# A change to a kernel

A Trainium2 kernel in Tile for eight cores. Each change is traced through the code before it is run; then its result is given, and at the end why.

## The inputs

From the reference program:

~~~python
kernel_name = 'mk_adj_resnorm_d2_adj_512_10e2f9'
_drawn_inputs = setup_float32
def setup_float32(seed: int = 0):
    np.random.seed(seed)
    _w = jnp.asarray
    def _rec_inputs():
        import jax
        import jax.numpy as jnp
        _gk = jax.random.key(0)
        x = -0.0005207 + 1.001 * jax.random.normal(jax.random.fold_in(_gk, 1), (16, 1024, 512), jnp.float32)
        _w = (1.0 + jnp.arange(1024, dtype=jnp.float32)) ** -0.5
        _w = _w / _w.mean()
        _pij = jnp.clip(0.015625 * _w[:, None] * _w[None, :], 0.0, 1.0)
        _a = jax.random.uniform(jax.random.fold_in(_gk, 2), (16, 1024, 1024)) < _pij
        _a = jnp.logical_or(_a, jnp.eye(1024, dtype=bool))
        _af = _a.astype(jnp.float32)
        adj = _af
        return x, adj
    x, adj = _rec_inputs()
    def _L0_gnn_setup():
        import jax, jax.numpy as jnp
        import numpy as np
        N = 4096
        F_IN = 512
        UNITS = 64
        HEADS = 8
        NEG_BIG = -10000000000.0
        key = jax.random.key(0)
        ks = jax.random.split(key, 7)
        X = jax.random.normal(ks[0], (1, N, F_IN), dtype=jnp.float32)
        A = (jax.random.uniform(ks[1], (1, N, N)) < 0.008).astype(jnp.float32)
        A = jnp.maximum(A, jnp.eye(N, dtype=jnp.float32)[None])
        glorot = lambda k, shp: jax.random.uniform(k, shp, jnp.float32, -1.0, 1.0) * jnp.sqrt(6.0 / (shp[-2] + shp[-1]))
        W = glorot(ks[2], (HEADS, F_IN, UNITS))
        b = jnp.zeros((HEADS, UNITS), dtype=jnp.float32)
        a_self = glorot(ks[3], (HEADS, UNITS, 1))[..., 0]
        a_neigh = glorot(ks[4], (HEADS, UNITS, 1))[..., 0]
        return {'X': X, 'A': A, 'W': W, 'b': b, 'a_self': a_self, 'a_neigh': a_neigh}
    _L0_gnn_all = _L0_gnn_setup()
    _L0_gnn_in = {k: v for k, v in _L0_gnn_all.items() if k in ('W', 'b', 'a_self', 'a_neigh', )}
    del _L0_gnn_all
    def _L1_gnn_setup():
        import jax, jax.numpy as jnp
        import numpy as np
        EPS = 1e-06
        key = jax.random.key(0)
        k1, k2, k3 = jax.random.split(key, 3)
        B, N, F, O = (8, 4096, 512, 512)
        x = jax.random.normal(k1, (B, N, F), dtype=jnp.float32)
        adj = jax.random.uniform(k2, (B, N, N), dtype=jnp.float32)
        W = jax.random.normal(k3, (O, 2 * F), dtype=jnp.float32) * (1.0 / np.sqrt(2 * F))
        return {'x': x, 'adj': adj, 'W': W}
    _L1_gnn_all = _L1_gnn_setup()
    _L1_gnn_in = {k: v for k, v in _L1_gnn_all.items() if k in ('W', )}
    del _L1_gnn_all
    return {
        "x": x,
        "adj": adj,
        "L0_gnn_W": _L0_gnn_in["W"],
        "L0_gnn_b": _L0_gnn_in["b"],
        "L0_gnn_a_self": _L0_gnn_in["a_self"],
        "L0_gnn_a_neigh": _L0_gnn_in["a_neigh"],
        "L1_gnn_W": _L1_gnn_in["W"],
    }
def setup_float32(seed=0):
    import zlib
    import numpy as np
    out = dict(_drawn_inputs(seed))
    spreads = {'L0_gnn_b': (0.0, 0.1)}
    factors = {}
    for name, (base, spread) in spreads.items():
        noise = np.random.default_rng([zlib.crc32(name.encode()), seed]).standard_normal(out[name].shape)
        drawn = base * np.exp(spread * noise) if base else spread * noise
        out[name] = jnp.asarray(drawn.astype(out[name].dtype))
    for name, factor in factors.items():
        out[name] = (out[name] * factor).astype(out[name].dtype)
    return out
def setup_inputs():
    return {k: jnp.asarray(v).astype(jnp.bfloat16) for k, v in setup_float32(0).items()}
~~~

## The kernel

This version passes the check below.

~~~python
from concourse import mybir, bass
from concourse.libnrt import PhysicalAddress, get_dma_mask_from_physical, logical_to_physical_core_id
from concourse.masks import make_identity
bf16 = mybir.dt.bfloat16
f32 = mybir.dt.float32
ALU = mybir.AluOpType
AF = mybir.ActivationFunctionType
ENG = mybir.EngineType
N, F, H, U = 1024, 512, 8, 64
NT, KT = N // 128, F // 128
NG = 2
TYPES = {0: "DMDMDMDM", 1: "DMDMDMDM"}
POOL = {"D": (0,), "M": (0, 1)}
ORDER = {"D": (1, 2, 3, 0), "M": (2, 3, 0, 1)}
TBUFS = {"D": 5, "M": 7}
BOUND = 50.0
def heads_of(g, kinds):
    return [h for h in range(H) if TYPES[g][h] in kinds]
def merge(main, side, start=0.0, end=1.0):
    n, m = len(main), len(side)
    k = 0
    for i, c in enumerate(main):
        c()
        due = m if end <= start else int(m * min(1.0, max(0.0, ((i + 1) / n - start) / (end - start))) + 1e-9)
        while k < due:
            side[k]()
            k += 1
    while k < m:
        side[k]()
        k += 1
def input_shard_spec():
    c = ("core_a", "core_b", "hbm")
    return {"x": (c, None, None), "adj": (c, None, None)}
def order_after(tc, later, earlier):
    tc.add_manual_dep(later.ins, earlier.ins.name,
                      mybir.DependencyInfo(mybir.DependencyClass.NoSync, mybir.DependencyReason.DATA),
                      reason="first matmul of the bank clears it")
def kernel(tc, ins, outs):
    nc = tc.nc
    x_d, adj_d, out = ins["x"], ins["adj"], outs[0]
    W0_d, b_d, as_d, an_d, W1_d = (ins["L0_gnn_W"], ins["L0_gnn_b"], ins["L0_gnn_a_self"], ins["L0_gnn_a_neigh"],
                                   ins["L1_gnn_W"])
    V, S, G, T_ = nc.vector, nc.scalar, nc.gpsimd, nc.tensor
    recv = nc.dram_tensor("recv", [7, NG * NT, 128, F], bf16)
    r_dram = nc.dram_tensor("r_rows", [NG, H, N], bf16)
    n_dram = nc.dram_tensor("n_rows", [NG, H, N], f32)
    with (
        tc.sbuf_pool(name="const", bufs=1) as cp,
        tc.sbuf_pool(name="big", bufs=1) as bp,
        tc.sbuf_pool(name="work", bufs=2) as wp,
        tc.sbuf_pool(name="small", bufs=4) as sp,
        tc.psum_pool(name="pg", bufs=4) as pg,
        tc.psum_pool(name="po", bufs=4) as po,
    ):
        ident = cp.tile([128, 128], bf16, name="ident")
        make_identity(nc, ident[:])
        ones = cp.tile([128, 128], bf16, name="ones")
        G.memset(ones[:], 1.0)
        eps_t = cp.tile([128, 1], f32, name="eps")
        G.memset(eps_t[:], 1e-5)
        brow = cp.tile([1, H * U], bf16, name="brow")
        a_s = cp.tile([128, 4], bf16, name="a_s")
        a_n = cp.tile([128, 4], bf16, name="a_n")
        ablk = cp.tile([128, 72], bf16, name="ablk")
        W0 = cp.tile([128, KT, H, U], bf16, name="W0")
        x_t = [bp.tile([128, NT, F], bf16, name="x%d" % g) for g in range(NG)]
        def load_x(g, eng):
            for q in range(2):
                eng.dma_start(out=x_t[g][:, 4 * q:4 * q + 4, :],
                              in_=x_d[g, 512 * q:512 * q + 512, :].rearrange("(t p) f -> p t f", p=128))
        a_nat = {}
        def load_a(g, eng):
            for ib in range(NT):
                a_nat[g, ib] = wp.tile([128, N], bf16, name="anat", bufs=10)
                eng.dma_start(out=a_nat[g, ib][:], in_=adj_d[g, ib * 128:ib * 128 + 128, :])
        for kt in range(KT):
            nc.sync.dma_start(out=W0[:, kt, :, :],
                                in_=W0_d[:, kt * 128:kt * 128 + 128, :].rearrange("h p u -> p h u"))
        nc.gpsimd.dma_start(out=a_s[:], in_=as_d[:, :].rearrange("(a b) u -> (b u) a", b=2))
        nc.gpsimd.dma_start(out=a_n[:], in_=an_d[:, :].rearrange("(a b) u -> (b u) a", b=2))
        nc.gpsimd.dma_start(out=brow[:], in_=b_d[:, :].rearrange("(o h) u -> o (h u)", o=1))
        load_x(0, nc.sync)
        load_x(1, nc.sync)
        load_a(0, nc.sync)
        W1n = [wp.tile([128, 2, 2 * F], bf16, name="TD", bufs=5) for _ in range(2)]
        for q in range(2):
            nc.sync.dma_start(out=W1n[q][:],
                              in_=W1_d[256 * q:256 * q + 256, :].rearrange("(t p) f -> p t f", p=128))
        G.memset(ablk[:], 0.0)
        for b in range(2):
            G.tensor_copy(out=ablk[64 * b:64 * b + 64, b:b + 55:18], in_=a_s[64 * b:64 * b + 64, :])
            G.tensor_copy(out=ablk[64 * b:64 * b + 64, 8 + b:8 + b + 55:18], in_=a_n[64 * b:64 * b + 64, :])
        Wa = cp.tile([128, KT, 16], bf16, name="Wa")
        Wl = cp.tile([128, KT, 16], bf16, name="Wl")
        def make_wa():
            W0T = wp.tile([128, 4, F], bf16, name="TD", bufs=5)
            for hp in range(4):
                ps = pg.tile([128, F], bf16, name="g")
                for kt in range(KT):
                    T_.transpose(ps[:, kt * 128:kt * 128 + 128], W0[:, kt, 2 * hp:2 * hp + 2, :], ident[:])
                (S.copy if hp % 2 else V.tensor_copy)(out=W0T[:, hp, :], in_=ps[:])
            ps = pg.tile([128, KT, 16], f32, name="g")
            first = None
            for kt in range(KT):
                for hp in range(4):
                    mm = T_.matmul(ps[:, kt, :], lhsT=W0T[:, hp, kt * 128:kt * 128 + 128],
                                   rhs=ablk[:, 16 * hp:16 * hp + 16], start=first is None, stop=kt == 3 and hp == 3)
                    if first is not None:
                        order_after(tc, mm, first)
                    first = mm
            V.tensor_copy(out=Wa[:], in_=ps[:])
            V.tensor_tensor(out=Wl[:], in0=ps[:], in1=Wa[:], op=ALU.subtract)
        xT, w_, iw_, vv_, r_, AT, fv, R_ = {}, {}, {}, {}, {}, {}, {}, {}
        top = cp.tile([128, NG], f32, name="top")
        def x_transpose(g):
            xT[g] = bp.tile([128, KT, N], bf16, name="xT", bufs=2)
            for q in range(4):
                ps = pg.tile([128, KT, 256], bf16, name="g")
                for it in range(2):
                    for kt in range(KT):
                        T_.transpose(ps[:, kt, it * 128:it * 128 + 128],
                                     x_t[g][:, 2 * q + it, kt * 128:kt * 128 + 128], ident[:])
                (S.copy if q % 2 else V.tensor_copy)(out=xT[g][:, :, 256 * q:256 * q + 256], in_=ps[:])
        def scalars(g):
            ps = pg.tile([128, NT, 16], f32, name="g")
            prev = None
            for it in range(NT):
                for kt in range(KT):
                    mm = T_.matmul(ps[:, it, :], lhsT=xT[g][:, kt, it * 128:it * 128 + 128], rhs=Wa[:, kt, :],
                                   start=prev is None, stop=it == NT - 1 and kt == KT - 1)
                    if prev is not None:
                        order_after(tc, mm, prev)
                    prev = mm
            V.tensor_reduce(out=top[:, g:g + 1], in_=ps[:], axis=mybir.AxisListType.XY, op=ALU.max,
                            apply_absolute_value=True)
            sc = cp.tile([128, NT, 16], f32, name="sc%d" % g)
            V.tensor_scalar(out=sc[:], in0=ps[:], scalar1=BOUND, scalar2=-BOUND, op0=ALU.min, op1=ALU.max)
            r_[g] = cp.tile([128, NT, H], bf16, name="r%d" % g)
            w_[g] = cp.tile([128, NT, H], f32, name="w%d" % g)
            iw_[g] = cp.tile([128, NT, H], f32, name="iw%d" % g)
            vv_[g] = cp.tile([128, NT, H], f32, name="vv%d" % g)
            S.activation(out=r_[g][:], in_=sc[:, :, 0:8], func=AF.Exp, scale=-0.8)
            S.activation(out=w_[g][:], in_=sc[:, :, 8:16], func=AF.Exp, scale=0.8)
            S.activation(out=iw_[g][:], in_=sc[:, :, 8:16], func=AF.Exp, scale=-0.8)
            S.activation(out=vv_[g][:], in_=sc[:, :, 8:16], func=AF.Exp, scale=0.2)
            for h in range(H):
                pass
            V.tensor_tensor(out=vv_[g][:, :, 1:8:2], in0=vv_[g][:, :, 1:8:2], in1=w_[g][:, :, 1:8:2], op=ALU.mult)
        def r_rows(g):
            rr = wp.tile([H, N], bf16, name="rr", bufs=1)
            ps = pg.tile([H, N], bf16, name="g")
            for it in range(NT):
                T_.transpose(ps[:, it * 128:it * 128 + 128], r_[g][:, it, :], ident[:])
            S.copy(out=rr[:], in_=ps[:])
            nc.sync.dma_start(out=r_dram[g], in_=rr[:])
        def load_r(g):
            for h in range(H):
                if TYPES[g][h] != "P":
                    R_[g, h] = wp.tile([128, N], bf16, name="R", bufs=8)
                    nc.sync.dma_start(out=R_[g, h][:], in_=r_dram[g, h:h + 1, :].broadcast_to([128, N]))
        def exact_attention(g):
            sn = cp.tile([128, NT, 16], f32, name="sn")
            fh = cp.tile([128, NT, U], bf16, name="fh")
            with tc.For_i(0, NT, 1) as it:
                ps = pg.tile([128, 16], f32, name="g")
                for kt in range(KT):
                    for Wp in (Wa, Wl):
                        T_.matmul(ps[:], lhsT=xT[g][:, kt, bass.ds(it * 128, 128)], rhs=Wp[:, kt, :],
                                  start=kt == 0 and Wp is Wa, stop=kt == KT - 1 and Wp is Wl)
                V.tensor_copy(out=sn[:, bass.ds(it, 1), :], in_=ps[:].unsqueeze(1))
            for h in range(H):
                nc.sync.dma_start(out=n_dram[g, h].rearrange("(t p) -> p t", p=128), in_=sn[:, :, 8 + h])
            with tc.For_i(0, H, 1) as h:
                with tc.For_i(0, NT, 1) as jt:
                    ps = pg.tile([128, U], f32, name="g")
                    T_.matmul(ps[:], lhsT=ones[0:1, :], rhs=brow[:, bass.ds(h * U, U)], start=True, stop=False)
                    for kt in range(KT):
                        T_.matmul(ps[:], lhsT=xT[g][:, kt, bass.ds(jt * 128, 128)], rhs=W0[:, kt, bass.ds(h, 1), :],
                                  start=False, stop=kt == KT - 1)
                    V.tensor_copy(out=fh[:, bass.ds(jt, 1), :], in_=ps[:].unsqueeze(1))
                nb = wp.tile([128, N], f32, name="TM", bufs=7)
                nc.sync.dma_start(out=nb[:], in_=n_dram[g, bass.ds(h, 1), :].broadcast_to([128, N]))
                with tc.For_i(0, NT, 1) as it:
                    am = wp.tile([128, N], bf16, name="TM", bufs=7)
                    nc.sync.dma_start(out=am[:], in_=adj_d[g, bass.ds(it * 128, 128), :])
                    e = wp.tile([128, N], f32, name="TM", bufs=7)
                    mk = wp.tile([128, N], f32, name="TM", bufs=7)
                    p = wp.tile([128, N], bf16, name="diag")
                    pT = wp.tile([128, NT, 128], bf16, name="diag")
                    one = sp.tile([128, 4], f32, name="one")
                    V.tensor_copy(out=one[:, 0:1].unsqueeze(2), in_=sn[:, bass.ds(it, 1), bass.ds(h, 1)])
                    S.activation(out=e[:], in_=nb[:], func=AF.Identity, bias=one[:, 0:1])
                    V.scalar_tensor_tensor(out=e[:], in0=e[:], scalar=0.2, in1=e[:], op0=ALU.mult, op1=ALU.max)
                    V.tensor_scalar(out=mk[:], in0=am[:], scalar1=1e10, scalar2=-1e10, op0=ALU.mult, op1=ALU.add)
                    V.tensor_tensor(out=e[:], in0=e[:], in1=mk[:], op=ALU.add)
                    V.tensor_reduce(out=one[:, 1:2], in_=e[:], axis=mybir.AxisListType.X, op=ALU.max, negate=True)
                    S.activation(out=p[:], in_=e[:], func=AF.Exp, bias=one[:, 1:2], accum_out=one[:, 2:3])
                    V.reciprocal(out=one[:, 3:4], in_=one[:, 2:3])
                    ps = pg.tile([128, NT, 128], bf16, name="g")
                    for jt in range(NT):
                        T_.transpose(ps[:, jt, :], p[:, jt * 128:jt * 128 + 128], ident[:])
                    V.tensor_copy(out=pT[:], in_=ps[:])
                    ps = pg.tile([128, U], f32, name="g")
                    for jt in range(NT):
                        T_.matmul(ps[:], lhsT=pT[:, jt, :], rhs=fh[:, jt, :], start=jt == 0, stop=jt == NT - 1)
                    hb = sp.tile([128, 1, U], bf16, name="hx", bufs=1)
                    V.tensor_scalar(out=hb[:, 0, :], in0=ps[:], scalar1=one[:, 3:4], scalar2=0.0, op0=ALU.mult,
                                    op1=ALU.max)
                    xs = x_t[g][:, bass.ds(it, 1), bass.ds(h * U, U)]
                    V.tensor_tensor(out=xs, in0=xs, in1=hb[:], op=ALU.add)
        cnt = cp.tile([1, 1], mybir.dt.int32, name="cnt")
        def count_bad():
            bad = cp.tile([128, NG], bf16, name="bad")
            V.tensor_scalar(out=bad[:], in0=top[:], scalar1=BOUND, scalar2=None, op0=ALU.is_gt)
            ps = pg.tile([1, NG], f32, name="g")
            T_.matmul(ps[:], lhsT=ones[:, 0:1], rhs=bad[:], start=True, stop=True)
            tot = cp.tile([1, 1], f32, name="tot")
            V.tensor_reduce(out=tot[:], in_=ps[:], axis=mybir.AxisListType.X, op=ALU.add)
            V.tensor_copy(out=cnt[:], in_=tot[:])
        def guard():
            val = nc.values_load(cnt[0:1, 0:1], min_val=0, max_val=128 * NG)
            with tc.If(val > 0):
                for g in range(NG):
                    exact_attention(g)
                for g in range(NG):
                    V.memset(xT[g][:], 0.0)
                V.memset(brow[:], 0.0)
                V.memset(fv[0][:, :, :, 0:U], 0.0)
        def at_chunks(g):
            AT[g] = bp.tile([128, NT, N], bf16, name="AT%d" % g)
            def tr(ib):
                ps = pg.tile([128, NT, 128], bf16, name="g")
                for jt in range(NT):
                    T_.transpose(ps[:, jt, :], a_nat[g, ib][:, jt * 128:jt * 128 + 128], ident[:])
                (V.tensor_copy if g == 0 and ib % 2 else S.copy)(out=AT[g][:, :, ib * 128:ib * 128 + 128], in_=ps[:])
            return [lambda ib=ib: tr(ib) for ib in range(NT)]
        def feat_chunks(g):
            fv[g] = bp.tile([128, NT, H, U + 1], bf16, name="fv", bufs=2)
            def one(jt):
                V.tensor_copy(out=fv[g][:, jt, :, U:U + 1], in_=vv_[g][:, jt, :].unsqueeze(2))
                ps = pg.tile([128, H, U], f32, name="g")
                T_.matmul(ps[:], lhsT=ones[0:1, :], rhs=brow[:], start=True, stop=False)
                for kt in range(KT):
                    T_.matmul(ps[:], lhsT=xT[g][:, kt, jt * 128:jt * 128 + 128], rhs=W0[:, kt, :, :], start=False,
                              stop=kt == KT - 1)
                V.tensor_tensor(out=fv[g][:, jt, :, 0:U], in0=ps[:],
                                in1=vv_[g][:, jt, :].unsqueeze(2).broadcast_to([128, H, U]), op=ALU.mult)
            return [lambda jt=jt: one(jt) for jt in range(NT)]
        rdeg, deg, uT = {}, {}, {}
        def head_chunks(g, h):
            kind = TYPES[g][h]
            st = {}
            def acc(it, lhsT, rhs, stop):
                b = it // 4
                mm = T_.matmul(st["O"][b][:, it % 4, 0:rhs.shape[-1]], lhsT=lhsT, rhs=rhs, start=b not in st,
                               stop=stop and it % 4 == 3)
                if b in st:
                    order_after(tc, mm, st[b])
                st[b] = mm
            st["T"] = {}
            def make(q):
                Tt = st["T"][q] = wp.tile([128, 2, N], bf16, name="T" + kind, bufs=TBUFS[kind])
                for e in range(2):
                    jt = 2 * q + e
                    if kind == "M":
                        S.activation(out=Tt[:, e, :], in_=R_[g, h][:], func=AF.Relu, bias=-1.0,
                                     scale=iw_[g][:, jt, h:h + 1])
                    else:
                        V.tensor_scalar(out=Tt[:, e, :], in0=R_[g, h][:], scalar1=w_[g][:, jt, h:h + 1],
                                        scalar2=None, op0=ALU.max)
                eng = G if q in POOL[kind] else V
                eng.tensor_tensor(out=Tt[:], in0=Tt[:], in1=AT[g][:, 2 * q:2 * q + 2, :], op=ALU.mult)
            def use(n):
                q = ORDER[kind][n]
                if n == 0:
                    st["O"] = [po.tile([128, 4, U + 1], f32, name="O") for _ in range(2)]
                Tt = st["T"].pop(q)
                for e in range(2):
                    jt = 2 * q + e
                    for it in range(NT):
                        sl = slice(it * 128, it * 128 + 128)
                        if kind != "D":
                            acc(it, AT[g][:, jt, sl], fv[g][:, jt, h, :], False)
                        acc(it, Tt[:, e, sl], fv[g][:, jt, h, :], n == 3 and e == 1)
                if n == 3:
                    O = st["O"]
                    rec = sp.tile([128, NT], f32, name="rec")
                    hb = sp.tile([128, NT, U], bf16, name="hb", bufs=2)
                    for b in range(2):
                        bs = slice(4 * b, 4 * b + 4)
                        V.reciprocal(out=rec[:, bs].unsqueeze(2), in_=O[b][:, :, 64:65])
                        V.scalar_tensor_tensor(out=hb[:, bs, :], in0=O[b][:, :, 0:64], scalar=0.0,
                                               in1=rec[:, bs].unsqueeze(2).broadcast_to([128, 4, U]),
                                               op0=ALU.max, op1=ALU.mult)
                        xs = x_t[g][:, bs, h * U:h * U + U]
                        V.tensor_tensor(out=xs, in0=xs, in1=hb[:, bs, :], op=ALU.add)
            return [lambda q=q: make(q) for q in range(4)], [lambda n=n: use(n) for n in range(4)]
        def degrees(g):
            deg[g] = cp.tile([128, NT], f32, name="deg%d" % g)
            rdeg[g] = cp.tile([128, NT], f32, name="rdeg%d" % g)
            ps = pg.tile([128, NT], f32, name="g")
            prev = None
            for it in range(NT):
                for jt in range(NT):
                    mm = T_.matmul(ps[:, it:it + 1], lhsT=AT[g][:, jt, it * 128:it * 128 + 128], rhs=ones[:, 0:1],
                                   start=prev is None, stop=it == NT - 1 and jt == NT - 1)
                    if prev is not None:
                        order_after(tc, mm, prev)
                    prev = mm
            V.tensor_scalar(out=deg[g][:], in0=ps[:], scalar1=1e-6, scalar2=None, op0=ALU.max)
            V.reciprocal(out=rdeg[g][:], in_=deg[g][:])
        def u_transpose(g, kt):
            if kt == 0:
                uT[g] = bp.tile([128, KT, N], bf16, name="xT", bufs=2)
            ps = pg.tile([128, N], bf16, name="g")
            for it in range(NT):
                T_.transpose(ps[:, it * 128:it * 128 + 128], x_t[g][:, it, kt * 128:kt * 128 + 128], ident[:])
            S.copy(out=uT[g][:, kt, :], in_=ps[:])
        def att_chunks():
            heads = [[head_chunks(g, h) for h in (2 * k, 2 * k + 1)] for g in range(NG) for k in range(KT)]
            chunks = [[], []]
            chunks[0] = list(heads[0][1][0])
            chunks[0].insert(2, heads[0][0][0][0])
            late = None
            for n, (D, M) in enumerate(heads):
                g = n // KT
                for q in range(4):
                    if q < 3:
                        chunks[g].append(D[0][q + 1])
                    elif n + 1 < len(heads):
                        chunks[g].append(heads[n + 1][0][0][0])
                    if n + 1 < len(heads):
                        chunks[g].append(heads[n + 1][1][0][q])
                    chunks[g].append(D[1][q])
                    chunks[g].append(M[1][q])
                    if q == 1 and late:
                        chunks[g].append(late)
                        late = None
                late = lambda g=g, kt=n % KT: u_transpose(g, kt)
                if n % KT == KT - 1:
                    chunks[g].append(late)
                    late = None
            return chunks
        W1T = cp.tile([128, 8, F], bf16, name="W1T")
        def centre_w1():
            sums = cp.tile([128, 8], f32, name="w1s")
            junk = sp.tile([128, F], bf16, name="tt", bufs=3)
            for q in range(2):
                for t in range(2):
                    for hf in range(2):
                        c = 4 * q + 2 * t + hf
                        S.activation(out=junk[:], in_=W1n[q][:, t, hf * F:hf * F + F], func=AF.Copy,
                                     accum_out=sums[:, c:c + 1])
            V.tensor_scalar(out=sums[:], in0=sums[:], scalar1=1.0 / F, scalar2=None, op0=ALU.mult)
            for q in range(2):
                for t in range(2):
                    for hf in range(2):
                        c = 4 * q + 2 * t + hf
                        wsl = W1n[q][:, t, hf * F:hf * F + F]
                        V.tensor_scalar(out=wsl, in0=wsl, scalar1=sums[:, c:c + 1], scalar2=None, op0=ALU.subtract)
        def w1_transpose(q):
            for kt in (2 * q, 2 * q + 1):
                ps = pg.tile([128, F], bf16, name="g")
                for ob in range(4):
                    T_.transpose(ps[:, ob * 128:ob * 128 + 128], W1n[ob // 2][:, ob % 2, kt * 128:kt * 128 + 128], ident[:])
                S.copy(out=W1T[:, kt, :], in_=ps[:])
        def layer1_chunks(g, ot):
            st = {"t1": {}}
            def stats(b):
                if b == 0:
                    st["mv"] = sp.tile([128, NT, 2], f32, name="mv0", bufs=1)
                    for n in ("rs", "sd", "dr", "q", "e1"):
                        st[n] = sp.tile([128, NT], f32, name=n + "0", bufs=1)
                mv = st["mv"]
                bs = slice(4 * b, 4 * b + 4)
                for it in range(4 * b, 4 * b + 4):
                    bt = sp.tile([128, 6], f32, name="st")
                    V.bn_stats(out=bt[:], in_=x_t[g][:, it, :])
                    V.bn_aggr(out=mv[:, it, :], in_=bt[:])
                sd, rs, dr, q, e1 = (st[n][:, bs] for n in ("sd", "rs", "dr", "q", "e1"))
                S.activation(out=sd.unsqueeze(2), in_=mv[:, bs, 1:2], func=AF.Sqrt, bias=eps_t[:])
                V.reciprocal(out=rs, in_=sd)
                V.tensor_tensor(out=dr, in0=deg[g][:, bs], in1=rs, op=ALU.mult)
                V.tensor_tensor(out=q, in0=rdeg[g][:, bs], in1=sd, op=ALU.mult)
                V.tensor_scalar(out=e1.unsqueeze(2), in0=mv[:, bs, 1:2], scalar1=1e-5, scalar2=1e-5, op0=ALU.add,
                                op1=ALU.mult)
                if b == 1:
                    st["y"] = bp.tile([128, NT, F], bf16, name="fv", bufs=2)
            def proj(t, off):
                ps = pg.tile([128, F], f32, name="g")
                for kt in range(KT):
                    T_.matmul(ps[:], lhsT=uT[g][:, kt, t * 128:t * 128 + 128], rhs=W1T[:, off + kt, :],
                              start=kt == 0, stop=kt == KT - 1)
                return ps
            def ymm(jt):
                S.activation(out=st["y"][:, jt, :], in_=proj(jt, KT)[:], func=AF.Copy, scale=st["rs"][:, jt:jt + 1])
            def z1mm(it):
                st["t1"][it] = sp.tile([128, F], bf16, name="t1", bufs=4)
                S.activation(out=st["t1"][it][:], in_=proj(it, 0)[:], func=AF.Copy, scale=st["dr"][:, it:it + 1])
            def zmm(it):
                sl = slice(it * 128, it * 128 + 128)
                ps = pg.tile([128, F], f32, name="g")
                T_.matmul(ps[:], lhsT=ident[:], rhs=st["t1"][it][:], start=True, stop=False)
                for jt in range(NT):
                    T_.matmul(ps[:], lhsT=AT[g][:, jt, sl], rhs=st["y"][:, jt, :], start=False, stop=jt == NT - 1)
                tt = sp.tile([128, F], bf16, name="tt", bufs=3)
                S.activation(out=tt[:], in_=ps[:], func=AF.Relu, scale=st["q"][:, it:it + 1])
                V.tensor_tensor(out=tt[:], in0=tt[:], in1=x_t[g][:, it, :], op=ALU.add)
                bt = sp.tile([128, 6], f32, name="st")
                mv = sp.tile([128, 2], f32, name="mv1")
                V.bn_stats(out=bt[:], in_=tt[:])
                V.bn_aggr(out=mv[:], in_=bt[:])
                rs = sp.tile([128, 1], f32, name="rs1")
                S.activation(out=rs[:], in_=mv[:, 1:2], func=AF.Sqrt, bias=st["e1"][:, it:it + 1])
                V.reciprocal(out=rs[:], in_=rs[:])
                V.tensor_scalar(out=ot[it][:, :], in0=tt[:], scalar1=mv[:, 0:1], scalar2=rs[:], op0=ALU.subtract,
                                op1=ALU.mult)
            z1 = [lambda t=t: z1mm(t) for t in range(NT)]
            z2 = [lambda t=t: zmm(t) for t in range(NT)]
            mixed = z1[:4] + [c for t in range(4) for c in (z2[t], z1[t + 4])] + z2[4:]
            return [lambda: stats(0), lambda: stats(1)] + [lambda t=t: ymm(t) for t in range(NT)] + mixed
        ot = {0: [wp.tile([128, F], bf16, name="ot%d" % i, bufs=1) for i in range(NT)]}
        at0 = at_chunks(0)
        with tc.manual_schedule(engines={ENG.PE, ENG.Activation, ENG.DVE}):
            warm = wp.tile([128, F], bf16, name="rr", bufs=1)
            V.memset(warm[:], 0.0)
            ps = pg.tile([128, F], f32, name="g")
            for _ in range(11):
                T_.matmul(ps[:], lhsT=warm[:, 0:128], rhs=warm[:], start=True, stop=True)
            make_wa()
            x_transpose(0)
            scalars(0)
            f0 = feat_chunks(0)
            f0[0]()
            r_rows(0)
            f0[1]()
            x_transpose(1)
            scalars(1)
            f0[2]()
            r_rows(1)
            count_bad()
            for c in f0[3:4] + at0[:4]:
                c()
        tc.no_sync_barrier()
        guard()
        load_r(0)
        for c in f0[4:5] + at0[4:6] + f0[5:6] + at0[6:] + f0[6:] + [centre_w1]:
            c()
        load_a(1, nc.sync)
        load_r(1)
        att = att_chunks()
        merge(att[0], feat_chunks(1) + [lambda: degrees(0)] + [lambda q=q: w1_transpose(q) for q in range(4)]
              + at_chunks(1) + [lambda: degrees(1)], 0.0, 0.7)
        merge(att[1], layer1_chunks(0, ot[0]), 0.0, 0.75)
        ot1 = [wp.tile([128, 4, F], bf16, name="TD", bufs=5) for _ in range(2)]
        ot[1] = [ot1[i // 4][:, i % 4, :] for i in range(NT)]
        for c in layer1_chunks(1, ot[1]):
            c()
        send(tc, nc, out, recv, ot)
def send(tc, nc, out, recv, ot):
    npc = NG * NT
    tiles = [ot[g][t] for g in range(NG) for t in range(NT)]
    with tc.collective(replica_groups=[list(range(8))], shared_outs=[recv[:, :, :, :]], sems=npc // 2) as cc:
        for arm in tc.SwitchCoreId([ENG.Pool, ENG.SP], n=256):
            r = arm.logical % 8
            base = arm.logical - r
            me = int(arm) % 128
            dst = logical_to_physical_core_id(base, arm.node_id_4, trn_type="TRN2")
            if r:
                pa = PhysicalAddress.from_phys(dst, node_id=arm.node_id_4)
                mask = get_dma_mask_from_physical(me, dst)
                for i in range(npc):
                    cc.remote_dma(recv[r - 1, i], tiles[i][:, :], remote_sem=cc.sems[i // 2], pid=pa.pnc,
                                  routing_id=pa.rid, dma_engine_mask=mask)
            else:
                cc.wait_entry_barrier(synchronizes=[recv[:, :, :, :]])
                n = 0
                for k in range(1, 8):
                    src = logical_to_physical_core_id(base + k, arm.node_id_4, trn_type="TRN2")
                    n += bin(get_dma_mask_from_physical(src, dst)).count("1")
                for i in range(0, npc, 2):
                    for t in (i, i + 1):
                        nc.sync.dma_start(out=out[t // 8, (t % 8) * 128:(t % 8) * 128 + 128, :], in_=tiles[t][:, :])
                    cc.wait_inc(cc.sems[i // 2], 2 * n, acquire=[recv[:, i:i + 2]])
                    for t in (i, i + 1):
                        nc.sync.dma_start(out=out[2 + t // 8:16:2, (t % 8) * 128:(t % 8) * 128 + 128, :],
                                          in_=recv[:, t])
~~~

## The check

Each version is built for the chip and then run in the instruction-level simulator with its race detector on. The run must end, and the outputs must be finite and agree with the reference within bounds. A version can fail by a data race, a semaphore race, a deadlock, NaN or inf, wrong values, a read of memory that it has not written, or a refusal by the build. The simulator fills memory that was never written with NaN and refuses most reads of bytes that still belong to an earlier tile. Tile gives a tile its slot at its first write; tiles of one tag take their slots in the order in which the code first writes them, while other ready work may be reordered; a deadlock over slots is found when the kernel is built.

## Change 1, to the kernel above

~~~diff
--- before.py
+++ after.py
@@ -80,12 +80,13 @@
         nc.gpsimd.dma_start(out=a_n[:], in_=an_d[:, :].rearrange("(a b) u -> (b u) a", b=2))
         nc.gpsimd.dma_start(out=brow[:], in_=b_d[:, :].rearrange("(o h) u -> o (h u)", o=1))
         load_x(0, nc.sync)
+        load_a(0, nc.sync)
         load_x(1, nc.sync)
-        load_a(0, nc.sync)
-        W1n = [wp.tile([128, 2, 2 * F], bf16, name="TD", bufs=5) for _ in range(2)]
-        for q in range(2):
-            nc.sync.dma_start(out=W1n[q][:],
-                              in_=W1_d[256 * q:256 * q + 256, :].rearrange("(t p) f -> p t f", p=128))
+        W1n = []
+        def load_w1():
+            for ob in range(4):
+                W1n.append(wp.tile([128, 2 * F], bf16, name="anat", bufs=10))
+                nc.sync.dma_start(out=W1n[ob][:], in_=W1_d[128 * ob:128 * ob + 128, :])
         G.memset(ablk[:], 0.0)
         for b in range(2):
             G.tensor_copy(out=ablk[64 * b:64 * b + 64, b:b + 55:18], in_=a_s[64 * b:64 * b + 64, :])
@@ -156,7 +157,7 @@
         def load_r(g):
             for h in range(H):
                 if TYPES[g][h] != "P":
-                    R_[g, h] = wp.tile([128, N], bf16, name="R", bufs=8)
+                    R_[g, h] = wp.tile([128, N], bf16, name="R", bufs=7)
                     nc.sync.dma_start(out=R_[g, h][:], in_=r_dram[g, h:h + 1, :].broadcast_to([128, N]))
         def exact_attention(g):
             sn = cp.tile([128, NT, 16], f32, name="sn")
@@ -181,20 +182,20 @@
                 nb = wp.tile([128, N], f32, name="TM", bufs=7)
                 nc.sync.dma_start(out=nb[:], in_=n_dram[g, bass.ds(h, 1), :].broadcast_to([128, N]))
                 with tc.For_i(0, NT, 1) as it:
-                    am = wp.tile([128, N], bf16, name="TM", bufs=7)
+                    am = wp.tile([128, N], bf16, name="diag", bufs=3)
                     nc.sync.dma_start(out=am[:], in_=adj_d[g, bass.ds(it * 128, 128), :])
-                    e = wp.tile([128, N], f32, name="TM", bufs=7)
-                    mk = wp.tile([128, N], f32, name="TM", bufs=7)
-                    p = wp.tile([128, N], bf16, name="diag")
-                    pT = wp.tile([128, NT, 128], bf16, name="diag")
+                    both = bp.tile([128, 2, N], f32, name="fv", bufs=2)
+                    e, mk = both[:, 0, :], both[:, 1, :]
+                    p = wp.tile([128, N], bf16, name="diag", bufs=3)
+                    pT = wp.tile([128, NT, 128], bf16, name="diag", bufs=3)
                     one = sp.tile([128, 4], f32, name="one")
                     V.tensor_copy(out=one[:, 0:1].unsqueeze(2), in_=sn[:, bass.ds(it, 1), bass.ds(h, 1)])
-                    S.activation(out=e[:], in_=nb[:], func=AF.Identity, bias=one[:, 0:1])
-                    V.scalar_tensor_tensor(out=e[:], in0=e[:], scalar=0.2, in1=e[:], op0=ALU.mult, op1=ALU.max)
-                    V.tensor_scalar(out=mk[:], in0=am[:], scalar1=1e10, scalar2=-1e10, op0=ALU.mult, op1=ALU.add)
-                    V.tensor_tensor(out=e[:], in0=e[:], in1=mk[:], op=ALU.add)
-                    V.tensor_reduce(out=one[:, 1:2], in_=e[:], axis=mybir.AxisListType.X, op=ALU.max, negate=True)
-                    S.activation(out=p[:], in_=e[:], func=AF.Exp, bias=one[:, 1:2], accum_out=one[:, 2:3])
+                    S.activation(out=e, in_=nb[:], func=AF.Identity, bias=one[:, 0:1])
+                    V.scalar_tensor_tensor(out=e, in0=e, scalar=0.2, in1=e, op0=ALU.mult, op1=ALU.max)
+                    V.tensor_scalar(out=mk, in0=am[:], scalar1=1e10, scalar2=-1e10, op0=ALU.mult, op1=ALU.add)
+                    V.tensor_tensor(out=e, in0=e, in1=mk, op=ALU.add)
+                    V.tensor_reduce(out=one[:, 1:2], in_=e, axis=mybir.AxisListType.X, op=ALU.max, negate=True)
+                    S.activation(out=p[:], in_=e, func=AF.Exp, bias=one[:, 1:2], accum_out=one[:, 2:3])
                     V.reciprocal(out=one[:, 3:4], in_=one[:, 2:3])
                     ps = pg.tile([128, NT, 128], bf16, name="g")
                     for jt in range(NT):
@@ -319,15 +320,14 @@
         def att_chunks():
             heads = [[head_chunks(g, h) for h in (2 * k, 2 * k + 1)] for g in range(NG) for k in range(KT)]
             chunks = [[], []]
-            chunks[0] = list(heads[0][1][0])
-            chunks[0].insert(2, heads[0][0][0][0])
+            first = [c for q in range(4) for c in (heads[0][1][0][q], heads[0][0][0][q])]
             late = None
             for n, (D, M) in enumerate(heads):
                 g = n // KT
                 for q in range(4):
-                    if q < 3:
+                    if q < 3 and n:
                         chunks[g].append(D[0][q + 1])
-                    elif n + 1 < len(heads):
+                    elif q == 3 and n + 1 < len(heads):
                         chunks[g].append(heads[n + 1][0][0][0])
                     if n + 1 < len(heads):
                         chunks[g].append(heads[n + 1][1][0][q])
@@ -340,7 +340,7 @@
                 if n % KT == KT - 1:
                     chunks[g].append(late)
                     late = None
-            return chunks
+            return first, chunks
         W1T = cp.tile([128, 8, F], bf16, name="W1T")
         def centre_w1():
             sums = cp.tile([128, 8], f32, name="w1s")
@@ -349,20 +349,20 @@
                 for t in range(2):
                     for hf in range(2):
                         c = 4 * q + 2 * t + hf
-                        S.activation(out=junk[:], in_=W1n[q][:, t, hf * F:hf * F + F], func=AF.Copy,
+                        S.activation(out=junk[:], in_=W1n[2 * q + t][:, hf * F:hf * F + F], func=AF.Copy,
                                      accum_out=sums[:, c:c + 1])
             V.tensor_scalar(out=sums[:], in0=sums[:], scalar1=1.0 / F, scalar2=None, op0=ALU.mult)
             for q in range(2):
                 for t in range(2):
                     for hf in range(2):
                         c = 4 * q + 2 * t + hf
-                        wsl = W1n[q][:, t, hf * F:hf * F + F]
+                        wsl = W1n[2 * q + t][:, hf * F:hf * F + F]
                         V.tensor_scalar(out=wsl, in0=wsl, scalar1=sums[:, c:c + 1], scalar2=None, op0=ALU.subtract)
         def w1_transpose(q):
             for kt in (2 * q, 2 * q + 1):
                 ps = pg.tile([128, F], bf16, name="g")
                 for ob in range(4):
-                    T_.transpose(ps[:, ob * 128:ob * 128 + 128], W1n[ob // 2][:, ob % 2, kt * 128:kt * 128 + 128], ident[:])
+                    T_.transpose(ps[:, ob * 128:ob * 128 + 128], W1n[ob][:, kt * 128:kt * 128 + 128], ident[:])
                 S.copy(out=W1T[:, kt, :], in_=ps[:])
         def layer1_chunks(g, ot):
             st = {"t1": {}}
@@ -431,24 +431,34 @@
             x_transpose(0)
             scalars(0)
             f0 = feat_chunks(0)
+            r_rows(0)
+            load_r(0)
             f0[0]()
-            r_rows(0)
+            for c in at0:
+                c()
+            first, att = att_chunks()
+            first[0]()
             f0[1]()
+            first[1]()
+            f0[2]()
+            first[2]()
             x_transpose(1)
+            first[3]()
+            f0[3]()
             scalars(1)
-            f0[2]()
+            first[4]()
             r_rows(1)
+            first[5]()
+            f0[4]()
             count_bad()
-            for c in f0[3:4] + at0[:4]:
+            for c in (first[6], f0[5], first[7], f0[6], f0[7]):
                 c()
         tc.no_sync_barrier()
         guard()
-        load_r(0)
-        for c in f0[4:5] + at0[4:6] + f0[5:6] + at0[6:] + f0[6:] + [centre_w1]:
-            c()
+        load_w1()
+        centre_w1()
         load_a(1, nc.sync)
         load_r(1)
-        att = att_chunks()
         merge(att[0], feat_chunks(1) + [lambda: degrees(0)] + [lambda q=q: w1_transpose(q) for q in range(4)]
               + at_chunks(1) + [lambda: degrees(1)], 0.0, 0.7)
         merge(att[1], layer1_chunks(0, ot[0]), 0.0, 0.75)
~~~

### Trace

1. The hunks in order.
 - Loads: `load_a(0)` moves before `load_x(1)`. W1 becomes four [128,1024] tiles of tag "anat" (10 slots), made in `load_w1`; it leaves tag "TD".
 - `load_r`: tag "R" goes from 8 slots to 7.
 - Guard: `am` moves to "diag" (2 to 3 slots); `e` and `mk` become halves of `both`, tag "fv" of pool `bp`.
 - `att_chunks`: head pair 0's makes become `first`; the `q < 3` arm gets `and n`.
 - `centre_w1`, `w1_transpose`: new indices into `W1n`.
 - Main: `load_r(0)`, all of `at0`, all of `f0` and `first` move inside the manual block, before the guard; `load_w1` and `centre_w1` follow the guard.

2. Loads. "anat" first writes are now a_nat[0,0..7] (8 of 10 slots), W1n[0..3], a_nat[1,0..7]. No slot wait exists for the first eight, so `load_x(1)` behind them is not held. W1n[0], W1n[1] take the two spare slots; W1n[2], W1n[3] take slots freed by `at0`, whose transposes all stand before the guard. Then 4 W1 tiles are live, leaving 6 slots for a_nat[1,0..5]. a_nat[1,6] and a_nat[1,7] need W1n tiles to end.

3. Can that wait close a circle? W1n's last readers are the `w1_transpose` chunks. They need W1n (already loaded), `ident` and a "g" bank. In the side list they are entries 9 to 12, before `at_chunks(1)` at 13 to 20, which are the readers of a_nat[1,*]. `load_r(1)` follows `load_a(1)` in the code; suppose R[1,*] also came only after `w1_transpose(3)`. The first reader of R[1,*] is the M make of heads[4], placed in the n = 3 part of att[0], the last quarter. Side entry 12 is due near 13/22 * 0.7 = 0.41 of att[0]. Nothing before that entry reads R[1,*]. The dependency runs one way.

4. W1 indices. Before, W1n[q][:, t, :] held row 256q + 128t + p. Now W1n[2q+t] holds row 128(2q+t) + p, the same. `W1n[ob // 2][:, ob % 2, ...]` becomes `W1n[ob]`, the same rows. `W1n.append` runs in `load_w1()`, called before `centre_w1()`. Each tile is wholly written by its DMA before the in-place subtract.

5. Tag "R" with 7 slots: R[0,0..6] fill them, and R[0,7] waits on the first release. M's reads of R[0,1] end with first[6], D's reads of R[0,0] with first[7]; both stand inside the manual block. Could the load of R[0,7], waiting for its slot, stop something first[6] needs? Behind it in the code comes only the r_dram[1] store of `r_rows(1)`. The S.copy into rr(1) needs rr(0)'s store, which was issued before `load_r(0)`. No make reads r_dram[1]. `load_x(1)` and `load_a(0)` are ahead. So R[0,7] always gets its slot, and its reader, the make of heads[3], comes after n = 0. R[1,0] then takes the other freed slot, and R[1,1] on follow the later heads' makes.

6. Is r_dram[0] written before `load_r(0)` reads it? `nc.sync.dma_start(out=r_dram[g], in_=rr[:])` precedes it in code by one line. Putting both on one queue orders nothing: the Trainium skill's DMA page says a dependent DMA needs the first one's completion wait. Tile derives that from the write-then-read of the same DRAM range, and there was no full barrier between the pair before either (`no_sync_barrier`).

7. Guard tiles. `both` is 2*1024*4 = 8192 bytes; an fv tile is 8*8*65*2 = 8320, so the slot size stays. Two "fv" slots: fv[0] holds one, `both` takes the other inside the loop and gives it back each trip; fv[1] is first written after the guard. "diag": am, p, pT are three tiles of 2048 bytes in 3 slots. "TM": four M tiles of head 1 are already live across the guard, and only `nb` is added, 5 of 7; with `e`, `mk` and `am` still in TM it would have been 8, which explains their move.

8. Operands: `e` and `mk` are [128,1024] fp32 SBUF views starting at partition 0; each vector instruction keeps its inputs in one quadrant. `e` and `mk` are written in full before any read. Legal.

9. Guard meaning. fv[0] is now complete for all eight jt before the guard, and `V.memset(fv[0][:, :, :, 0:U], 0.0)` covers all of them; the denominator column U stays. fv[1] is still computed later from the zeroed xT and brow. `count_bad` still follows `scalars(1)`, so both columns of `top` exist.

10. Chunk list, n = 0. `first` is M0,D0,M1,D1,M2,D2,M3,D3. In chunks, q = 0..2 add no D make, q = 3 adds heads[1] D make 0. No make is repeated or lost. For n = 1, q = 0: D make 1, then use(0), which pops q = 1, present. q = 3: use(3) pops 0, made at the end of n = 0. M uses pop 2,3,0,1, all made one pair earlier. Last pair n = 7: both `n + 1` tests fail, D makes 1..3 still added.

11. Slots for T. "TD": W0T (1) plus four D tiles = 5 of 5, and W0T ends with `make_wa` anyway. At n = 0, q = 3 only D0 and the new D0 are live. "TM": 4 live, make adds a fifth, use frees one. Fine. ot1 later takes two TD slots after the makes.

12. Manual order of PE, Activation and DVE. Could the in-order engines meet a circle? Each chunk's PE, S and V parts are emitted in the same relative order, so a "g" bank is always freed by an instruction whose own inputs come earlier. The only outside waits are DMAs: R[0,0], R[0,1] (after r_rows(0), already emitted), x1, a_nat[0]. GpSimd multiplies for q in POOL read AT[0], complete after `at0`, and touch SBUF only. No PSUM operand goes to GpSimd.

13. Closures. `att_chunks()` is called before fv[1], R_[1,*], w_[1], AT[1] exist. `head_chunks` reads only TYPES at that time; the rest is looked up when a chunk runs. `u_transpose` is likewise deferred, and `chunks[g].append(late)` stores an existing lambda.

14. Space: diag +2048, R -2048, W1n out of TD without changing its 5 slots, anat still 10 * 2048, fv unchanged. The net is 0 bytes.

15. Weighing: the riskiest new access is R[0,7]'s DMA, which waits for a slot inside the block; it is closed by first[6] and first[7] standing before the barrier. Next is a_nat[1,6], closed by the side list's order. No fault was found, so the forecast is that the version passes.

Verdict before the run: it passes the check (chance of passing: 87 in 100).

### Result

The version passed the check.

## Why change 1 passed

A near version deadlocked:

~~~text
concourse.bass_interp.DeadlockException: Deadlock detected!
Tile TD_614 (needed by I-615, InstTensorScalarPtr from kernel.py::269) is waiting for a slot of tag 'TD' (without tag= or offset=, a tile's tag is its name) of pool 'work' (bufs=5); all of that tag's slots are held by TD_155, TD_156, TD_453, TD_510, TD_583.
If the tiles on a line above must be live at the same time, raise bufs= for their tag or give some of them another tag.
Core 0, ins I-616, InstTensorScalarPtr from kernel.py::269 deadlocked waiting for instruction I-615, InstTensorScalarPtr from kernel.py::269 to start in instruction I-616
[cut]
~~~

From that version to this one (the hunks that bear on the fault; 5 others are left out):

~~~diff
--- before.py
+++ after.py
@@ -83,8 +83,9 @@
         load_a(0, nc.sync)
         load_x(1, nc.sync)
-        W1n = [wp.tile([128, 2, 2 * F], bf16, name="TD", bufs=5) for _ in range(2)]
-        for q in range(2):
-            nc.sync.dma_start(out=W1n[q][:],
-                              in_=W1_d[256 * q:256 * q + 256, :].rearrange("(t p) f -> p t f", p=128))
+        W1n = []
+        def load_w1():
+            for ob in range(4):
+                W1n.append(wp.tile([128, 2 * F], bf16, name="anat", bufs=10))
+                nc.sync.dma_start(out=W1n[ob][:], in_=W1_d[128 * ob:128 * ob + 128, :])
         G.memset(ablk[:], 0.0)
         for b in range(2):
@@ -455,4 +456,5 @@
         tc.no_sync_barrier()
         guard()
+        load_w1()
         centre_w1()
         load_a(1, nc.sync)
~~~

The change builds all four D tiles of head 0 (`first[1]`, `first[3]`, `first[5]`, `first[7]`) inside the manual block, before the guard. Their readers, the D `use` chunks, come only in the later `merge(att[0], ...)`, so four "TD" slots of `bufs=5` stay held at once. W0T is the only other "TD" tile there, and its last reader is in `make_wa`.

The near version also kept two W1n tiles in "TD". Their last readers are the `w1_transpose` chunks, also in that merge. Two plus three D tiles fill five slots, and the fourth D make has none. The code that would free a slot stands behind `tc.no_sync_barrier()`, so it cannot come before that make.

The message fits: TD_614 waits while TD_155, TD_156, TD_453, TD_510 and TD_583 hold all five. The first two are likely W1n and the others D makes 0 to 2; it names no owners. It was found at build, so no program resulted.

The passing line is `W1n.append(wp.tile([128, 2 * F], bf16, name="anat", bufs=10))`, called through `load_w1()` after `guard()`. The earlier passing kernel kept W1n in "TD" safely because it built D tiles among their uses, at most two live. The deciding rule, that a held slot is not reused until its tile's readers are done, comes from the message and the Tile rules.

On a chip. No chip run of this version is shown, and a pass in the simulator leaves that open.

The trace in hindsight. Step 11 decided it: "W0T (1) plus four D tiles = 5 of 5", right on recount, with step 2 placing W1n in "anat". The weighing put R[0,7] first, while the near run failed on "TD".

One step is false. Step 12 says "The only outside waits are DMAs". GpSimd also feeds the block: `G.memset(ones[:], 1.0)` and the `G.tensor_copy` calls into `ablk`, which `make_wa` reads on PE. Those writes stand before the block and wait on nothing in it, so its conclusion holds.

The pass settles steps 3 and 5: neither the "anat" nor the "R" slot waits close a circle. Whether the guard's arm (steps 7 to 9) computes right values is not shown; these inputs need not enter it.

To carry over. When tile writes are moved ahead of their readers into a manually ordered block, count every tile of that tag still live at the last such write, including unrelated tiles that share the tag, against its `bufs`.
